# A change to a kernel

A Trainium2 kernel in raw Bass. Each change is traced through the code before it is run; then its result is given, and at the end why.

## The inputs

From the reference program:

~~~python
kernel_name = 'mk_flamingo_gated_d1_seqx_r8_0db9f5'
~~~

The reference program's inputs, by name, type and shape:

~~~text
x: float32 [32, 64, 512]
ctx_4096: float32 [32, 64, 512]
g_xattn: float32 [1]
g_ffn: float32 [1]
L0_xattn_Wq: float32 [512, 4096]
L0_xattn_Wk: float32 [512, 512]
L0_xattn_Wv: float32 [512, 512]
L0_xattn_Wo: float32 [4096, 512]
L0_ffn_router_w: float32 [512, 16]
L0_ffn_router_b: float32 [16]
L0_ffn_router_bias: float32 [16]
L0_ffn_ew1: float32 [16, 512, 128]
L0_ffn_eb1: float32 [16, 128]
L0_ffn_ew2: float32 [16, 512, 128]
L0_ffn_eb2: float32 [16, 128]
L0_ffn_ew3: float32 [16, 128, 512]
L0_ffn_eb3: float32 [16, 512]
L0_ffn_sw1: float32 [512, 256]
L0_ffn_sb1: float32 [256]
L0_ffn_sw2: float32 [512, 256]
L0_ffn_sb2: float32 [256]
L0_ffn_sw3: float32 [256, 512]
L0_ffn_sb3: float32 [512]
~~~

## The kernel

This version passes the check below. Parts that the changes do not touch are left out, as marked.

~~~python
from contextlib import ExitStack
import numpy as np
import concourse.bass as bass
import concourse.mybir as mybir
from concourse.alu_op_type import AluOpType as ALU
ACT = mybir.ActivationFunctionType
AX = mybir.AxisListType
F32 = mybir.dt.float32
F32R = mybir.dt.float32r
P = 128
BATCH = 32
SQ = 64
SC = 64
D = 512
C = D // P
DH = 128
NKV = 4
HG = 8
T = BATCH * SQ
TILES = T // P
OCTETS = T // 512
QUADS = T // 256
QB = 4
KEYS = SQ + SC
# ... lines 25 to 28 left out
SCALE = DH ** -0.5
LOWEST = -3.0e38
class Buffers:
    def __init__(self, nc, stack):
        self.nc, self.stack = nc, stack
    def sb(self, name, shape, dt=F32):
        return self.stack.enter_context(self.nc.sbuf_tensor(name, shape, dt))
    def ps(self, name, shape, dt=F32):
        return self.stack.enter_context(self.nc.psum_tensor(name, shape, dt))
    def sem(self, name):
        return self.stack.enter_context(self.nc.semaphore(name))
def f32(ap):
    return ap.bitcast(F32)
def first(i):
    return isinstance(i, int) and i == 0
def three_pass(pe, out, w_hi, w_lo, x_hi, x_lo, first, last):
    pe.matmul(out, w_hi, x_hi, start=first, stop=False)
    pe.matmul(out, w_lo, x_hi, start=False, stop=False)
    return pe.matmul(out, w_hi, x_lo, start=False, stop=last)
# ... lines 48 to 53 stand in the diff
        kv_raw = b.sb("kv_raw", [P, 2, C, D])
        wk_hi = b.sb("wk_hi", [P, C, D], F32R)
# ... lines 56 to 65 stand in the diff
        std = b.sb("std", [P, TILES])
        rstd = b.sb("rstd", [P, TILES])
        gates = b.sb("gates", [P, 2])
# ... lines 69 to 78 stand in the diff
        gains_made = b.sem("gains_made")
        stats_made = b.sem("stats_made")
        meanvar_made = b.sem("meanvar_made")
        std_made = b.sem("std_made")
        rstd_made = b.sem("rstd_made")
        normed_made = b.sem("normed_made")
        kv_hi_made = b.sem("kv_hi_made")
        kv_lo_made = b.sem("kv_lo_made")
# ... lines 87 to 143 stand in the diff
            pool.memset(ones[:], 1.0).then_inc(consts_made, 1)
            pool.memset(eps[:], EPS).then_inc(consts_made, 1)
            pool.wait_ge(consts_made, 3)
            pool.affine_select(out=ident[:], in_=ident[:], compare_op=ALU.not_equal, fill=1.0, base=0,
                               pattern=[[-1, P]], channel_multiplier=1).then_inc(consts_made, 1)
            for i, name in enumerate(("g_xattn", "g_ffn")):
                src = a[name].rearrange("(a b) -> a b", a=1).to_broadcast([P, 1])
                pool.dma_start(gates[:, i:i + 1], src).then_inc(gates_in, 16)
        @block.scalar
        def _(act):
# ... lines 154 to 204 stand in the diff
                for n in range(lo, hi):
                    dve.bn_stats(stats[:, n, :], y[:, n, :]).then_inc(stats_made, 1)
                for n in range(lo, hi):
                    dve.wait_ge(stats_made, n + 1)
                    dve.bn_aggr(mean_var[:, n, :], stats[:, n, :]).then_inc(meanvar_made, 1)
# ... lines 210 to 331 stand in the diff
        octet(t, t, 0)
    with eng.Fori(1, NKV) as g:
        octet(4 * g - 1, 3, g)
        octet(4 * g, 0, g)
        with eng.Fori(1, 3) as o:
            octet(4 * g + o, o, g)
    octet(15, 3, NKV)
STEPS = NKV * BATCH
class Step:
# ... lines 341 to 346 left out
        self.quad = 2 * t + 1 + j // 4
        self.query = not plain or self.quad < STEPS // 4
        self.out = not plain or 3 <= self.m < STEPS + 3
        self.half = (j + 1) % 2
# ... lines 351 to 355 left out
    def at_least(self, m):
        return not isinstance(self.t, int) or self.m >= m
def stage_two(nc, a, common, scratch):
    y, ident, gain = common["y"], common["ident"], common["gain_attn"]
    with ExitStack() as stack:
        b = Buffers(nc, stack)
        wq_hi = b.sb("wq_hi", [P, C, HG * DH], F32R)
        wq_lo = b.sb("wq_lo", [P, C, HG * DH], F32R)
        wo_hi = b.sb("wo_hi", [P, HG, D], F32R)
        wo_lo = b.sb("wo_lo", [P, HG, D], F32R)
        w_raw = [b.sb(f"w_raw{i}", [P, 1024]) for i in range(2)]
# ... lines 367 to 378 stand in the diff
        p_hi = b.sb("p_hi", [KEYS, 512], F32R)
        p_lo = b.sb("p_lo", [KEYS, 512], F32R)
        zeros = b.sb("zeros", [P, 1, D])
        o_hi = [b.sb(f"o_hi{i}", [P, HG, P], F32R) for i in range(2)]
        o_lo = [b.sb(f"o_lo{i}", [P, HG, P], F32R) for i in range(2)]
        ps_q = [b.ps(f"ps_q{i}", [P, 512]) for i in range(2)]
        ps_s = b.ps("ps_s", [P, 4, 2, KEYS])
        ps_p = b.ps("ps_p", [KEYS, 4, P])
        ps_o = b.ps("ps_o", [P, HG, SQ])
# ... lines 388 to 395 stand in the diff
        w_lo_made = b.sem("w_lo_made")
        queries = b.sem("queries")
        q_hi_made = b.sem("q_hi_made")
        q_lo_made = b.sem("q_lo_made")
        scored = b.sem("scored")
# ... lines 401 to 405 left out
        p_made = b.sem("p_made")
# ... lines 407 to 409 left out
        weighted = b.sem("weighted")
# ... lines 411 to 436 left out
        def _(sp):
            def load_piece(g, i):
                if not (first(g) and i < 2):
                    sp.wait_ge(w_lo_made, PIECES * g + i - 1)
                src = wq_v[g, :, :, 256 * i:256 * i + 256] if i < 4 else wo_v[g, :, 2 * i - 8:2 * i - 6, :]
# ... lines 442 to 487 stand in the diff
            over_octets(sp, octet)
            sp.wait_ge(cleared, 16 * STEPS // 8)
        @block.gpsimd
# ... lines 491 to 493 left out
        def _(act):
            def split_piece(g, i):
                act.wait_ge(raw_in[i % 2], 16 * (4 * g + i // 2 + 1))
                if not first(g):
                    if i < 4:
                        act.wait_ge(queries, 32 * g - 4 + i + 1)
                    else:
                        act.wait_ge(halves, 32 * g - 1 + (i - 4) // 2)
                act.activation(piece_of(wq_hi, wo_hi, i), piece_raw(i), ACT.Copy).then_inc(w_hi_made, 1)
            def query_hi(quad, quad_parity, p):
                act.wait_ge(queries, 4 * quad + p + 1)
                if p == 0 and not (isinstance(quad, int) and quad < 2):
# ... lines 506 to 511 stand in the diff
                    act.wait_ge(scored, m + 1)
                    if s.at_least(1):
                        act.wait_ge(folded, m)
                    act.activation(s_cross[:], ps_s[:, :, 1], ACT.Copy).then_inc(cross_copied, 1)
                if s.pv:
                    act.wait_ge(p_turned, m)
                    if s.at_least(2):
                        act.wait_ge(weighted, m - 1)
# ... lines 520 to 529 stand in the diff
                    act.wait_ge(weighted, m)
                    if j % 2 == 1 and s.at_least(5):
                        act.wait_ge(halves, m - 3)
# ... lines 533 to 538 stand in the diff
            for i in range(4):
# ... lines 540 to 545 stand in the diff
        @block.vector
        def _(dve):
            def split_piece(g, i):
                dve.wait_ge(w_hi_made, PIECES * g + i + 1)
                dve.tensor_tensor(piece_of(wq_lo, wo_lo, i), piece_raw(i), f32(piece_of(wq_hi, wo_hi, i)),
                                  ALU.subtract).then_inc(w_lo_made, 1)
            def query_lo(quad, quad_parity, p):
                dve.wait_ge(q_hi_made, 4 * quad + p + 1)
# ... lines 554 to 559 stand in the diff
                                         op0=ALU.mult, op1=ALU.add).then_inc(added, 1)
            def step(s, o, g):
# ... lines 562 to 567 stand in the diff
                if s.pv:
                    dve.wait_ge(p_hi_made, m)
                    dve.tensor_tensor(p_lo[:], ps_p[:].rearrange("k i t -> k (i t)"), f32(p_hi[:]),
                                      ALU.subtract).then_inc(p_lo_made, 1)
                if s.add:
                    tile = 4 * o + (j - 5) // 2
                    add_pair(s, tile % TILES if isinstance(tile, int) else tile)
                if s.scores:
                    dve.wait_ge(exp_made, m + 1)
                    dve.reciprocal(rsums[:], sums[:]).then_inc(rsums_made, 1)
# ... lines 578 to 584 stand in the diff
                    dve.tensor_tensor(o_lo[s.last_parity][:, :, s.last_token], ps_o[:],
# ... lines 586 to 591 stand in the diff
            for i in range(4):
# ... lines 593 to 598 stand in the diff
            add_pair(Step(16, 3), TILES - 1)
        @block.tensor
        def _(pe):
            def project_queries(quad, quad_parity, p, h):
                for c in range(C):
                    n = slice((2 * p + h) * DH, (2 * p + h + 1) * DH)
                    last = three_pass(pe, ps_q[p % 2][:, 256 * h:256 * h + 256], wq_hi[:, c, n], wq_lo[:, c, n],
                                      xt[quad_parity][:, 0, c, :], xt[quad_parity][:, 1, c, :],
                                      c == 0, c == C - 1)
                if h == 1:
                    last.then_inc(queries, 1)
            def score(s):
# ... lines 611 to 617 stand in the diff
                k = kt[quad_parity]
                for i in range(4):
                    heads = slice(2 * i, 2 * i + 2)
                    pe.matmul(ps_s[:, i], q_hi[quad_parity][:, batch, heads].rearrange("p h t -> p (h t)"),
                              k[:, :, batch], start=True, stop=False)
                    last = pe.matmul(ps_s[:, i, 0], q_lo[quad_parity][:, batch, heads].rearrange("p h t -> p (h t)"),
                                     k[:, 0, batch], start=False, stop=True)
                last.then_inc(scored, 1)
# ... lines 626 to 632 stand in the diff
                v = vt[quad_parity]
                three_pass(pe, ps_o[:].rearrange("p h t -> p (h t)"), v[:, batch, 0], v[:, batch, 1], p_hi[:], p_lo[:],
                           True, True).then_inc(weighted, 1)
            def project_out(s, o, g):
# ... lines 637 to 642 left out
                for h in range(4 * s.half, 4 * s.half + 4):
                    last = three_pass(pe, ps_y[:], o_hi[s.pair_parity][:, h, :], o_lo[s.pair_parity][:, h, :],
                                      wo_hi[:, h, :], wo_lo[:, h, :], h == 0, h == HG - 1)
                last.then_inc(halves, 1)
            def turn(s):
                pe.wait_ge(p_made, s.m)
                if s.at_least(2):
                    pe.wait_ge(p_lo_made, s.m - 1)
                for i in range(4):
                    last = pe.transpose(ps_p[:, i], p_sb[:, i], ident[:])
                last.then_inc(p_turned, 1)
            def step(s, o, g):
                t, m, j = s.t, s.m, s.j
                last_octet = isinstance(o, int) and o == 3
                p, quad_parity = j % 4, (1 + j // 4) % 2
# ... lines 658 to 661 left out
                if s.query:
                    if p == 0:
                        pe.wait_ge(xt_in[quad_parity], 16 * (t + 1 + j // 4))
                    if last_octet and j >= 4:
                        pe.wait_ge(w_lo_made, PIECES * g + p + 1)
                    pe.wait_ge(q_lo_made, 4 * s.quad + p - 1)
# ... lines 668 to 683 left out
SLOT = 256
SLOTS = (2 * T + E * (SLOT - 1)) // SLOT
ROOM = -(-SLOTS // 2) * 2
class SharedHalf:
    def __init__(self, b, half, ps_up, ps_down, y, moe):
        self.half, self.ps_up, self.ps_down, self.y, self.moe = half, ps_up, ps_down, y, moe
# ... lines 690 to 713 left out
    def act_split(self, act):
        act.wait_ge(self.raw_in, 48)
        act.activation(self.w_hi[:], self.w_raw, ACT.Copy).then_inc(self.w_hi_made, 1)
    def act_job(self, act, o):
# ... lines 718 to 721 left out
        act.activation(self.silu[r], self.ps_up[2 * r][:], ACT.Silu,
                       bias=self.moe["shared_bias"][:, 0, self.half:self.half + 1]).then_inc(self.silu_made, 1)
# ... lines 724 to 726 left out
        act.activation(self.h_hi[r][:], self.h_sb[r], ACT.Copy).then_inc(self.h_hi_made, 1)
    def dve_split(self, dve):
        dve.wait_ge(self.w_hi_made, 1)
        dve.tensor_tensor(self.w_lo[:], self.w_raw, f32(self.w_hi[:]), ALU.subtract).then_inc(self.w_lo_made, 1)
    def dve_h(self, dve, o):
# ... lines 732 to 735 left out
        dve.scalar_tensor_tensor(out=self.h_sb[r], in0=self.ps_up[2 * r + 1][:],
                                 scalar=self.moe["shared_bias"][:, 1, self.half:self.half + 1],
                                 in1=self.silu[r], op0=ALU.add, op1=ALU.mult).then_inc(self.h_made, 1)
        dve.wait_ge(self.h_hi_made, o + 1)
        dve.tensor_tensor(self.h_lo[r][:], self.h_sb[r], f32(self.h_hi[r][:]),
                          ALU.subtract).then_inc(self.h_lo_made, 1)
    def dve_add(self, dve, o, gain, combined=None):
        for i in range(4):
# ... lines 744 to 747 left out
            dve.scalar_tensor_tensor(out=self.y[:, n, :], in0=self.ps_down[i][:], scalar=gain[:],
                                     in1=self.y[:, n, :], op0=ALU.mult, op1=ALU.add).then_inc(self.y_added, 1)
    def pe_up(self, pe, o):
# ... lines 751 to 756 left out
        for k in range(2):
            for c in range(C):
                n = slice(INTER * c, INTER * c + INTER)
                last = three_pass(pe, self.ps_up[2 * r + k][:], self.w_hi[:, k, n], self.w_lo[:, k, n],
# ... lines 761 to 786 left out
def route(nc, a, common, scratch, moe):
    y, ident, gain, ones_r = common["y"], common["ident"], common["gain_ffn"], common["ones_r"]
    x_hi, x_lo = moe["x_hi"], moe["x_lo"]
    with ExitStack() as stack:
        b = Buffers(nc, stack)
        stats = b.sb("stats3", [P, TILES, 6])
        mean_var = b.sb("mean_var3", [P, TILES, 2])
        std = b.sb("std3", [P, TILES])
        rstd = b.sb("rstd3", [P, TILES])
        eps = b.sb("eps3", [P, 1])
        normed = b.sb("normed3", [P, TILES, D])
# ... lines 798 to 820 left out
        before = b.sb("before", [P, E, E])
# ... lines 822 to 845 left out
        ps_t = [bank[:].rearrange("p (c t) -> p c t", c=C) for bank in banks[0:2]]
# ... lines 847 to 854 left out
        consts_made = b.sem("consts3_made")
# ... lines 856 to 858 left out
        rstd_made = b.sem("rstd3_made")
        normed_made = b.sem("normed3_made")
# ... lines 861 to 930 left out
        def _(act):
# ... lines 932 to 939 left out
            def std_of(o):
                act.wait_ge(meanvar_made, 4 * o + 4)
                tiles = slice(4 * o, 4 * o + 4)
                act.activation(std[:, tiles], mean_var[:, tiles, 1], ACT.Sqrt, bias=eps[:]).then_inc(std_made, 1)
# ... lines 944 to 970 left out
        def _(dve):
            def stats_of(lo, hi):
                for n in range(lo, hi):
                    dve.bn_stats(stats[:, n, :], y[:, n, :]).then_inc(stats_made, 1)
                for n in range(lo, hi):
                    dve.wait_ge(stats_made, n + 1)
                    dve.bn_aggr(mean_var[:, n, :], stats[:, n, :]).then_inc(meanvar_made, 1)
            def normalise(n):
                dve.tensor_scalar(normed[:, n, :], y[:, n, :], mean_var[:, n, 0:1], rstd[:, n:n + 1],
                                  ALU.subtract, ALU.mult).then_inc(normed_made, 1)
# ... lines 981 to 992 left out
            def rstd_of(o):
                tiles = slice(4 * o, 4 * o + 4)
                dve.wait_ge(std_made, o + 1)
                dve.reciprocal(rstd[:, tiles], std[:, tiles]).then_inc(rstd_made, 1)
                dve.wait_ge(rstd_made, o + 1)
# ... lines 998 to 1183 left out
    y, ident, gain = common["y"], common["ident"], common["gain_ffn"]
# ... lines 1185 to 1199 left out
        ps_t = [bank[:].rearrange("p (c t) -> p c t", c=C) for bank in banks[0:2]]
# ... lines 1201 to 1203 left out
        x_in = [b.sem(f"slot_x_in{i}") for i in range(2)]
# ... lines 1205 to 1434 left out
def program(nc, a, out):
    scratch = {
# ... lines 1437 to 1439 left out
        "slots_x": nc.dram_tensor("slots_x", (ROOM * SLOT, D), F32, kind="Internal").ap(),
        "slots_y": nc.dram_tensor("slots_y", (SLOTS * SLOT, D), F32, kind="Internal").ap(),
# ... lines 1442 to 1446 left out
            "ident": b.sb("ident", [P, P]),
            "ones_r": b.sb("ones_r", [P, P], F32R),
# ... lines 1449 to 1468 left out
~~~

## The check

Each version is built for the chip and then run in the instruction-level simulator with its race detector on. The run must end, and the outputs must be finite and agree with the reference within bounds. A version can fail by a data race, a semaphore race, a deadlock, NaN or inf, wrong values, a read of memory that it has not written, or a refusal by the build. The simulator fills memory that was never written with NaN and refuses most reads of bytes that still belong to an earlier tile.

## Change 1, to the kernel above

~~~diff
--- before.py
+++ after.py
@@ -48,6 +48,8 @@
 def stage_one(nc, a, common, scratch):
     y, ident, ones_r = common["y"], common["ident"], common["ones_r"]
     gain_attn, gain_ffn = common["gain_attn"], common["gain_ffn"]
+    scratch["k_full"] = nc.dram_tensor("k_full", (NKV, QUADS, P, QB * KEYS), F32, kind="Internal").ap()
+    scratch["v_full"] = nc.dram_tensor("v_full", (NKV, QUADS, KEYS, QB, DH), F32, kind="Internal").ap()
     with ExitStack() as stack:
         b = Buffers(nc, stack)
         ctx_raw = b.sb("ctx_raw", [P, 4, D])
@@ -56,10 +58,10 @@
         wk_lo = b.sb("wk_lo", [P, C, D], F32R)
         wv_hi = b.sb("wv_hi", [P, C, D], F32R)
         wv_lo = b.sb("wv_lo", [P, C, D], F32R)
-        tok_hi = b.sb("tok_hi", [P, 2, C, 512], F32R)
-        tok_lo = b.sb("tok_lo", [P, 2, C, 512], F32R)
-        k_out = [b.sb(f"k_out{i}", [P, 2, 2, QB, KEYS], F32R) for i in range(2)]
-        v_out = [b.sb(f"v_out{i}", [P, NKV, 2, DH], F32R) for i in range(2)]
+        tok_hi = [b.sb(f"tok_hi{i}", [P, 2, C, 512], F32R) for i in range(2)]
+        tok_lo = [b.sb(f"tok_lo{i}", [P, 2, C, 512], F32R) for i in range(2)]
+        k_out = [b.sb(f"k_out{i}", [P, 2, QB, KEYS]) for i in range(NKV)]
+        v_out = [b.sb(f"v_out{i}", [P, NKV, DH]) for i in range(4)]
         normed = [b.sb(f"normed{i}", [P, D]) for i in range(2)]
         stats = b.sb("stats", [P, TILES, 6])
         mean_var = b.sb("mean_var", [P, TILES, 2])
@@ -69,10 +71,11 @@
         eps = b.sb("eps", [P, 1])
         ones = b.sb("ones", [P, P])
         ps_t = [b.ps(f"ps_t{i}", [P, C, P]) for i in range(2)]
-        ps_a = [b.ps(f"ps_a{i}", [P, 512]) for i in range(2)]
-        x_in = b.sem("x_in")
-        ctx_in = b.sem("ctx_in")
-        kv_in = b.sem("kv_in")
+        ps_v = [b.ps(f"ps_v{i}", [P, 512]) for i in range(2)]
+        ps_k = [b.ps(f"ps_k{i}", [P, 512]) for i in range(2)]
+        x_in = [b.sem(f"x_in{i}") for i in range(OCTETS)]
+        ctx_in = [b.sem(f"ctx_in{i}") for i in range(2)]
+        kv_in = [b.sem(f"kv_in{i}") for i in range(4)]
         gates_in = b.sem("gates_in")
         consts_made = b.sem("consts_made")
         ones_copied = b.sem("ones_copied")
@@ -87,57 +90,61 @@
         transposed = b.sem("transposed")
         tok_hi_made = b.sem("tok_hi_made")
         tok_lo_made = b.sem("tok_lo_made")
-        projected = b.sem("projected")
-        out_hi_made = b.sem("out_hi_made")
-        out_lo_made = b.sem("out_lo_made")
-        k_stored = [b.sem(f"k_stored{i}") for i in range(2)]
-        v_stored = [b.sem(f"v_stored{i}") for i in range(2)]
-        x_stored = b.sem("x_stored")
+        v_done = b.sem("v_done")
+        k_done = b.sem("k_done")
+        v_copied = b.sem("v_copied")
+        k_copied = b.sem("k_copied")
+        k_stored = [b.sem(f"k_stored{i}") for i in range(NKV)]
+        v_stored = [b.sem(f"v_stored{i}") for i in range(4)]
+        x_stored = [b.sem(f"x_stored{i}") for i in range(2)]
         x_v = a["x"].rearrange("b s d -> (b s) d").rearrange("(o i p) d -> o p i d", i=4, p=P)
         ctx_v = a["ctx_4096"].rearrange("b s d -> (b s) d").rearrange("(o i p) d -> o p i d", i=4, p=P)
+        weights = [a[name].rearrange("(c p) n -> p c n", p=P) for name in ("L0_xattn_Wv", "L0_xattn_Wk")]
         UNITS = 8
-        JOBS = 16
+        def half_of(w, piece):
+            return w[:, 2 * (piece % 2):2 * (piece % 2) + 2]
         block = stack.enter_context(nc.Block())
         @block.sync
         def _(sp):
-            sp.dma_start(kv_raw[:, 0], a["L0_xattn_Wv"].rearrange("(c p) n -> p c n", p=P)).then_inc(kv_in, 16)
-            sp.dma_start(ctx_raw[:], ctx_v[0]).then_inc(ctx_in, 16)
-            sp.dma_start(y[:, 0:4, :], x_v[0]).then_inc(x_in, 16)
-            sp.wait_ge(kv_in, 16)
-            sp.dma_start(kv_raw[:, 1], a["L0_xattn_Wk"].rearrange("(c p) n -> p c n", p=P)).then_inc(kv_in, 16)
+            def load_kv(piece):
+                sp.dma_start(half_of(kv_raw[:, piece // 2], piece),
+                             half_of(weights[piece // 2], piece)).then_inc(kv_in[piece], 16)
+            sp.dma_start(ctx_raw[:, 0], ctx_v[0][:, 0]).then_inc(ctx_in[0], 16)
+            load_kv(0)
+            load_kv(1)
+            sp.dma_start(y[:, 0:4, :], x_v[0]).then_inc(x_in[0], 16)
+            sp.dma_start(ctx_raw[:, 1:4], ctx_v[0][:, 1:4]).then_inc(ctx_in[1], 16)
+            load_kv(2)
+            load_kv(3)
             for o in range(1, OCTETS):
-                sp.wait_ge(x_in, 16 * o)
-                sp.dma_start(y[:, 4 * o:4 * o + 4, :], x_v[o]).then_inc(x_in, 16)
-            def octet(o, more):
+                sp.dma_start(y[:, 4 * o:4 * o + 4, :], x_v[o]).then_inc(x_in[o], 16)
+            for o in range(OCTETS):
                 for u in range(UNITS):
                     src, i = u % 2, u // 2
-                    if u == 7:
-                        if more:
-                            sp.wait_ge(transposed, UNITS * o + 7)
-                            sp.dma_start(ctx_raw[:], ctx_v[o + 1]).then_inc(ctx_in, 16)
-                    sp.wait_ge(out_lo_made, JOBS * o + u + 1)
+                    if u == 7 and o + 1 < OCTETS:
+                        sp.wait_ge(transposed, UNITS * o + 7)
+                        sp.dma_start(ctx_raw[:, 0], ctx_v[o + 1][:, 0]).then_inc(ctx_in[0], 16)
+                        sp.dma_start(ctx_raw[:, 1:4], ctx_v[o + 1][:, 1:4]).then_inc(ctx_in[1], 16)
+                    sp.wait_ge(v_copied, UNITS * o + u + 1)
                     for bb in range(2):
                         batch = (i % 2) * 2 + bb
-                        dst = scratch["v"][:, 2 * o + i // 2, src * 64:src * 64 + 64, batch]
-                        sp.dma_start(dst.rearrange("g t h d -> t g (h d)"),
-                                     f32(v_out[u % 2][64 * bb:64 * bb + 64]).rearrange("t g h d -> t g (h d)")
-                                     ).then_inc(v_stored[u % 2], 16)
-                for half in range(2):
-                    for s, tok in enumerate((tok_hi, tok_lo)):
-                        sp.dma_start(scratch["x"][2 * o + half, :, s],
-                                     f32(tok[:, 1, :, 256 * half:256 * half + 256])).then_inc(x_stored, 16)
+                        dst = scratch["v_full"][:, 2 * o + i // 2, src * 64:src * 64 + 64, batch]
+                        sp.dma_start(dst.rearrange("g t d -> t g d"),
+                                     v_out[u % 4][64 * bb:64 * bb + 64]).then_inc(v_stored[u % 4], 16)
+                    if u in (4, 7):
+                        half = u // 7
+                        for s, tok in enumerate((tok_hi[o % 2], tok_lo[o % 2])):
+                            sp.dma_start(scratch["x"][2 * o + half, :, s],
+                                         f32(tok[:, 1, :, 256 * half:256 * half + 256])).then_inc(x_stored[o % 2], 16)
                 for g in range(NKV):
-                    sp.wait_ge(out_lo_made, JOBS * o + UNITS + 2 * g + 2)
-                    sp.dma_start(scratch["k"][g, bass.ds(2 * o, 2)].rearrange("q p n -> p q n"),
-                                 f32(k_out[g % 2][:]).rearrange("p q h b k -> p q (h b k)")
-                                 ).then_inc(k_stored[g % 2], 16)
-            with sp.Fori(0, OCTETS - 1) as o:
-                octet(o, True)
-            octet(OCTETS - 1, False)
+                    sp.wait_ge(k_copied, UNITS * o + 2 * g + 2)
+                    sp.dma_start(scratch["k_full"][g, 2 * o:2 * o + 2].rearrange("q p n -> p q n"),
+                                 k_out[g][:].rearrange("p q b k -> p q (b k)")).then_inc(k_stored[g], 16)
+            for i in range(4):
+                sp.wait_ge(k_stored[i], 16 * OCTETS)
+                sp.wait_ge(v_stored[i], 16 * 4 * OCTETS)
             for i in range(2):
-                sp.wait_ge(k_stored[i], 16 * OCTETS * NKV // 2)
-                sp.wait_ge(v_stored[i], 16 * OCTETS * UNITS)
-            sp.wait_ge(x_stored, 16 * 4 * OCTETS)
+                sp.wait_ge(x_stored[i], 16 * 2 * OCTETS)
         @block.gpsimd
         def _(pool):
             pool.memset(ident[:], 0.0).then_inc(consts_made, 1)
@@ -154,51 +161,44 @@
             def std_of(lo, hi):
                 act.wait_ge(meanvar_made, hi)
                 act.activation(std[:, lo:hi], mean_var[:, lo:hi, 1], ACT.Sqrt, bias=eps[:]).then_inc(std_made, 1)
-            def split_hi(i, hi):
-                act.wait_ge(kv_in, 16 * (i + 1))
-                act.activation(hi[:], kv_raw[:, i], ACT.Copy, scale=(1.0, SCALE)[i]).then_inc(kv_hi_made, 1)
+            def split_hi(piece, hi):
+                act.wait_ge(kv_in[piece], 16)
+                act.activation(half_of(hi, piece), half_of(kv_raw[:, piece // 2], piece), ACT.Copy,
+                               scale=(1.0, SCALE)[piece // 2]).then_inc(kv_hi_made, 1)
+            def tok(o, u):
+                src, i = u % 2, u // 2
+                act.wait_ge(transposed, UNITS * o + u + 1)
+                if u == 0 and o >= 2:
+                    act.wait_ge(x_stored[o % 2], 64)
+                act.activation(tok_hi[o % 2][:, src, :, i * P:(i + 1) * P], ps_t[u % 2][:],
+                               ACT.Copy).then_inc(tok_hi_made, 1)
+            def v_copy(o, u):
+                n = UNITS * o + u
+                act.wait_ge(v_done, n + 1)
+                if n >= 4:
+                    act.wait_ge(v_stored[u % 4], 32 * (n // 4))
+                act.activation(v_out[u % 4][:], ps_v[u % 2][:].rearrange("p (g d) -> p g d", g=NKV),
+                               ACT.Copy).then_inc(v_copied, 1)
+            tok(0, 0)
             split_hi(0, wv_hi)
-            def octet(o):
-                def tok(u):
-                    src, i = u % 2, u // 2
-                    act.wait_ge(transposed, UNITS * o + u + 1)
-                    if u == 0 and not first(o):
-                        act.wait_ge(x_stored, 64 * o)
-                    act.activation(tok_hi[:, src, :, i * P:(i + 1) * P], ps_t[u % 2][:],
-                                   ACT.Copy).then_inc(tok_hi_made, 1)
-                def v_job(u):
-                    act.wait_ge(projected, JOBS * o + u + 1)
-                    if not (first(o) and u < 2):
-                        act.wait_ge(v_stored[u % 2], 32 * (4 * o + u // 2))
-                    act.activation(v_out[u % 2][:, :, 0, :], ps_a[u % 2][:].rearrange("p (g d) -> p g d", g=NKV),
-                                   ACT.Copy).then_inc(out_hi_made, 1)
-                tok(0)
-                if first(o):
-                    act.wait_ge(consts_made, 4)
+            split_hi(1, wv_hi)
+            std_of(0, 4)
+            act.wait_ge(consts_made, 4)
+            act.activation(ones_r[:], ones[:], ACT.Copy).then_inc(ones_copied, 1)
+            for o in range(OCTETS):
+                for u in range(UNITS):
+                    if u + 1 < UNITS:
+                        tok(o, u + 1)
+                    v_copy(o, u)
+                    if o == 0 and u in (1, 2):
+                        split_hi(1 + u, wk_hi)
+                if o == 0:
+                    std_of(4, TILES)
                     act.wait_ge(gates_in, 32)
                     act.activation(gain_attn[:], gates[:, 0:1], ACT.Tanh).then_inc(gains_made, 1)
                     act.activation(gain_ffn[:], gates[:, 1:2], ACT.Tanh).then_inc(gains_made, 1)
-                    act.activation(ones_r[:], ones[:], ACT.Copy).then_inc(ones_copied, 1)
-                    std_of(0, 4)
-                    split_hi(1, wk_hi)
-                for u in range(1, UNITS):
-                    tok(u)
-                    v_job(u - 1)
-                v_job(UNITS - 1)
-                if first(o):
-                    std_of(4, TILES)
-                for g in range(NKV):
-                    for src in range(2):
-                        job = UNITS + 2 * g + src
-                        act.wait_ge(projected, JOBS * o + job + 1)
-                        if src == 0 and not (first(o) and g < 2):
-                            act.wait_ge(k_stored[g % 2], 16 * (2 * o + g // 2))
-                        act.activation(k_out[g % 2][:, :, 0, :, 64 * src:64 * src + 64],
-                                       ps_a[job % 2][:].rearrange("p (q b t) -> p q b t", q=2, b=QB),
-                                       ACT.Copy).then_inc(out_hi_made, 1)
-            octet(0)
-            with act.Fori(1, OCTETS) as o:
-                octet(o)
+                if o + 1 < OCTETS:
+                    tok(o + 1, 0)
         @block.vector
         def _(dve):
             def stats_of(lo, hi):
@@ -210,122 +210,111 @@
             def rstd_of(lo, hi, count):
                 dve.wait_ge(std_made, count)
                 dve.reciprocal(rstd[:, lo:hi], std[:, lo:hi]).then_inc(rstd_made, 1)
-            def split_low(i, lo, hi):
-                dve.wait_ge(kv_hi_made, i + 1)
-                dve.scalar_tensor_tensor(out=lo[:].rearrange("p c n -> p (c n)"),
-                                         in0=kv_raw[:, i].rearrange("p c n -> p (c n)"), scalar=(1.0, SCALE)[i],
-                                         in1=f32(hi[:]).rearrange("p c n -> p (c n)"),
+                dve.wait_ge(rstd_made, count)
+            def split_low(piece, lo, hi):
+                dve.wait_ge(kv_hi_made, piece + 1)
+                dve.scalar_tensor_tensor(out=half_of(lo, piece), in0=half_of(kv_raw[:, piece // 2], piece),
+                                         scalar=(1.0, SCALE)[piece // 2], in1=f32(half_of(hi, piece)),
                                          op0=ALU.mult, op1=ALU.subtract).then_inc(kv_lo_made, 1)
-            def normalise(o, i):
-                if not (first(o) and i < 2):
-                    dve.wait_ge(transposed, UNITS * o + 2 * i - 2)
-                n = 4 * o + i
-                n = slice(n, n + 1) if first(o) else bass.ds(n, 1)
-                dve.tensor_scalar(normed[i % 2][:], y[:, n, :].squeeze(1), mean_var[:, n, 0],
-                                  rstd[:, n], ALU.subtract, ALU.mult).then_inc(normed_made, 1)
-            def octet(o):
-                def tok_low(u):
-                    src, i = u % 2, u // 2
-                    dve.wait_ge(tok_hi_made, UNITS * o + u + 1)
-                    dve.tensor_tensor(tok_lo[:, src, :, i * P:(i + 1) * P], ps_t[u % 2][:],
-                                      f32(tok_hi[:, src, :, i * P:(i + 1) * P]),
-                                      ALU.subtract).then_inc(tok_lo_made, 1)
-                def v_low(u):
-                    dve.wait_ge(out_hi_made, JOBS * o + u + 1)
-                    dve.tensor_tensor(v_out[u % 2][:, :, 1, :], ps_a[u % 2][:].rearrange("p (g d) -> p g d", g=NKV),
-                                      f32(v_out[u % 2][:, :, 0, :]), ALU.subtract).then_inc(out_lo_made, 1)
-                if first(o):
-                    split_low(0, wv_lo, wv_hi)
-                    tok_low(0)
-                    dve.wait_ge(x_in, 16)
-                    stats_of(0, 4)
-                    rstd_of(0, 4, 1)
-                    dve.wait_ge(rstd_made, 1)
-                normalise(o, 0)
-                normalise(o, 1)
-                if first(o):
-                    split_low(1, wk_lo, wk_hi)
-                else:
-                    tok_low(0)
-                for u in range(1, UNITS):
-                    tok_low(u)
+            def normalise(n):
+                if n >= 2:
+                    dve.wait_ge(transposed, 2 * n - 2)
+                dve.tensor_scalar(normed[n % 2][:], y[:, n, :], mean_var[:, n, 0:1],
+                                  rstd[:, n:n + 1], ALU.subtract, ALU.mult).then_inc(normed_made, 1)
+            def tok_low(o, u):
+                src, i = u % 2, u // 2
+                dve.wait_ge(tok_hi_made, UNITS * o + u + 1)
+                dve.tensor_tensor(tok_lo[o % 2][:, src, :, i * P:(i + 1) * P], ps_t[u % 2][:],
+                                  f32(tok_hi[o % 2][:, src, :, i * P:(i + 1) * P]),
+                                  ALU.subtract).then_inc(tok_lo_made, 1)
+            def k_copy(o, job):
+                g, src = job // 2, job % 2
+                dve.wait_ge(k_done, UNITS * o + job + 1)
+                if src == 0 and o:
+                    dve.wait_ge(k_stored[g], 16 * o)
+                dve.tensor_copy(k_out[g][:, :, :, 64 * src:64 * src + 64],
+                                ps_k[job % 2][:].rearrange("p (q b t) -> p q b t", q=2, b=QB)).then_inc(k_copied, 1)
+            tok_low(0, 0)
+            split_low(0, wv_lo, wv_hi)
+            split_low(1, wv_lo, wv_hi)
+            dve.wait_ge(x_in[0], 16)
+            stats_of(0, 4)
+            rstd_of(0, 4, 1)
+            normalise(0)
+            normalise(1)
+            for o in range(OCTETS):
+                for u in range(UNITS):
+                    if u + 1 < UNITS:
+                        tok_low(o, u + 1)
                     if u in (1, 3):
-                        normalise(o, 2 + u // 2)
-                    v_low(u - 1)
-                    if first(o) and u < 7:
-                        if u % 2:
-                            dve.wait_ge(x_in, 16 * (u // 2 + 2))
-                        stats_of(2 + 2 * u, 4 + 2 * u)
-                v_low(UNITS - 1)
-                if first(o):
+                        normalise(4 * o + 2 + u // 2)
+                    if o == 0 and u in (1, 2):
+                        split_low(1 + u, wk_lo, wk_hi)
+                    if o == 0 and u >= 2:
+                        if u % 2 == 0:
+                            dve.wait_ge(x_in[u // 2], 16)
+                        stats_of(2 * u, 2 * u + 2)
+                if o == 0:
                     rstd_of(4, TILES, 2)
-                    dve.wait_ge(rstd_made, 2)
-                for g in range(NKV):
-                    for src in range(2):
-                        job = UNITS + 2 * g + src
-                        keys = slice(64 * src, 64 * src + 64)
-                        dve.wait_ge(out_hi_made, JOBS * o + job + 1)
-                        for q in range(2):
-                            last = dve.tensor_tensor(
-                                k_out[g % 2][:, q, 1, :, keys],
-                                ps_a[job % 2][:, 256 * q:256 * q + 256].rearrange("p (b t) -> p b t", b=QB),
-                                f32(k_out[g % 2][:, q, 0, :, keys]), ALU.subtract)
-                        last.then_inc(out_lo_made, 1)
-            octet(0)
-            with dve.Fori(1, OCTETS) as o:
-                octet(o)
+                for job in range(UNITS):
+                    k_copy(o, job)
+                    if o + 1 < OCTETS and job in (0, 1):
+                        normalise(4 * o + 4 + job)
+                    if o + 1 < OCTETS and job == 4:
+                        tok_low(o + 1, 0)
         @block.tensor
         def _(pe):
             pe.wait_ge(consts_made, 4)
-            def octet(o):
-                def transposes(u):
-                    src, i = u % 2, u // 2
-                    if u == 0:
-                        pe.wait_ge(ctx_in, 16 * (o + 1))
-                    if src == 1:
-                        pe.wait_ge(normed_made, 4 * o + i + 1)
-                    if not (first(o) and u < 2):
-                        pe.wait_ge(tok_lo_made, UNITS * o + u - 1)
-                    tile = normed[i % 2] if src else ctx_raw[:, i, :]
-                    for c in range(C):
-                        last = pe.transpose(ps_t[u % 2][:, c, :], tile[:, c * P:(c + 1) * P], ident[:])
-                    last.then_inc(transposed, 1)
-                def free_ps_a(job):
-                    if not (first(o) and job < 2):
-                        pe.wait_ge(out_lo_made, JOBS * o + job - 1)
-                def v_job(u):
-                    src, i = u % 2, u // 2
-                    if first(o) and u == 0:
-                        pe.wait_ge(kv_lo_made, 1)
-                    pe.wait_ge(tok_lo_made, UNITS * o + u + 1)
-                    free_ps_a(u)
-                    for c in range(C):
-                        t = slice(i * P, (i + 1) * P)
-                        last = three_pass(pe, ps_a[u % 2][:], tok_hi[:, src, c, t], tok_lo[:, src, c, t],
-                                          wv_hi[:, c, :], wv_lo[:, c, :], c == 0, c == C - 1)
-                    last.then_inc(projected, 1)
-                transposes(0)
-                if first(o):
-                    v_job(0)
-                for u in range(1, UNITS):
-                    transposes(u)
-                    if not (first(o) and u == 1):
-                        v_job(u - 1)
-                v_job(UNITS - 1)
-                if first(o):
-                    pe.wait_ge(kv_lo_made, 2)
-                for g in range(NKV):
-                    for src in range(2):
-                        job = UNITS + 2 * g + src
-                        free_ps_a(job)
-                        for c in range(C):
-                            n = slice(g * DH, (g + 1) * DH)
-                            last = three_pass(pe, ps_a[job % 2][:], wk_hi[:, c, n], wk_lo[:, c, n],
-                                              tok_hi[:, src, c, :], tok_lo[:, src, c, :], c == 0, c == C - 1)
-                        last.then_inc(projected, 1)
-            octet(0)
-            with pe.Fori(1, OCTETS) as o:
-                octet(o)
+            def transposes(o, u):
+                src, i = u % 2, u // 2
+                n = UNITS * o + u
+                if src == 0:
+                    pe.wait_ge(ctx_in[min(i, 1)], 16 * (o + 1))
+                else:
+                    pe.wait_ge(normed_made, 4 * o + i + 1)
+                if n >= 2:
+                    pe.wait_ge(tok_lo_made, n - 1)
+                tile = normed[i % 2] if src else ctx_raw[:, i, :]
+                for c in range(C):
+                    last = pe.transpose(ps_t[u % 2][:, c, :], tile[:, c * P:(c + 1) * P], ident[:])
+                last.then_inc(transposed, 1)
+            def v_job(o, u):
+                src, i = u % 2, u // 2
+                n = UNITS * o + u
+                pe.wait_ge(tok_lo_made, n + 1)
+                if n >= 2:
+                    pe.wait_ge(v_copied, n - 1)
+                for c in range(C):
+                    if n == 0 and c % 2 == 0:
+                        pe.wait_ge(kv_lo_made, 1 + c // 2)
+                    t = slice(i * P, (i + 1) * P)
+                    last = three_pass(pe, ps_v[u % 2][:], tok_hi[o % 2][:, src, c, t], tok_lo[o % 2][:, src, c, t],
+                                      wv_hi[:, c, :], wv_lo[:, c, :], c == 0, c == C - 1)
+                last.then_inc(v_done, 1)
+            def k_job(o, job):
+                g, src = job // 2, job % 2
+                n = UNITS * o + job
+                if n >= 2:
+                    pe.wait_ge(k_copied, n - 1)
+                for c in range(C):
+                    d = slice(g * DH, (g + 1) * DH)
+                    last = three_pass(pe, ps_k[job % 2][:], wk_hi[:, c, d], wk_lo[:, c, d],
+                                      tok_hi[o % 2][:, src, c, :], tok_lo[o % 2][:, src, c, :], c == 0, c == C - 1)
+                last.then_inc(k_done, 1)
+            transposes(0, 0)
+            for o in range(OCTETS):
+                for u in range(UNITS):
+                    if u + 1 < UNITS and not (o == 0 and u == 0):
+                        transposes(o, u + 1)
+                    v_job(o, u)
+                    if o == 0 and u == 0:
+                        transposes(0, 1)
+                if o == 0:
+                    pe.wait_ge(kv_lo_made, 4)
+                for job in range(UNITS):
+                    if o + 1 < OCTETS and job == 5:
+                        transposes(o + 1, 0)
+                    k_job(o, job)
 def over_octets(eng, octet):
     octet(0, 0, 0)
     with eng.Fori(1, 3) as t:
@@ -367,12 +356,13 @@
         xt = [b.sb(f"xt{i}", [P, 2, C, 256], F32R) for i in range(2)]
         kt = [b.sb(f"kt{i}", [P, 2, QB, KEYS], F32R) for i in range(2)]
         vt = [b.sb(f"vt{i}", [KEYS, QB, 2, DH], F32R) for i in range(2)]
+        kt_raw = b.sb("kt_raw", [P, QB, KEYS])
+        vt_raw = b.sb("vt_raw", [KEYS, QB, DH])
         q_hi = [b.sb(f"q_hi{i}", [P, QB, HG, SQ], F32R) for i in range(2)]
         q_lo = [b.sb(f"q_lo{i}", [P, QB, HG, SQ], F32R) for i in range(2)]
         s_cross = b.sb("s_cross", [P, 4, KEYS])
         s_sb = b.sb("s_sb", [P, 4, KEYS])
         nmax = b.sb("nmax", [P, 4])
-        e_sb = b.sb("e_sb", [P, 4, KEYS])
         sums = b.sb("sums", [P, 4])
         rsums = b.sb("rsums", [P, 4])
         p_sb = b.sb("p_sb", [P, 4, KEYS])
@@ -388,8 +378,12 @@
         ps_y = b.ps("ps_y", [P, 512])
         raw_in = [b.sem(f"raw_in{i}") for i in range(2)]
         xt_in = [b.sem(f"xt_in{i}") for i in range(2)]
-        kt_in = [b.sem(f"kt_in{i}") for i in range(2)]
-        vt_in = [b.sem(f"vt_in{i}") for i in range(2)]
+        kt_in = b.sem("kt_in")
+        vt_in = b.sem("vt_in")
+        k_hi_made = b.sem("k_hi_made")
+        k_lo_made = b.sem("k_lo_made")
+        v_hi_made = b.sem("v_hi_made")
+        v_lo_made = b.sem("v_lo_made")
         zeros_made = b.sem("zeros_made")
         cleared = b.sem("cleared")
         w_hi_made = b.sem("w_hi_made")
@@ -442,46 +436,45 @@
                 sp.dma_start(piece_raw(i), src).then_inc(raw_in[i % 2], 16)
             def load_xt(quad_in_head, parity):
                 sp.dma_start(f32(xt[parity][:]), scratch["x"][quad_in_head]).then_inc(xt_in[parity], 16)
-            def load_kt(g, quad_in_head, parity):
-                sp.dma_start(f32(kt[parity][:]).rearrange("p h b k -> p (h b k)"),
-                             scratch["k"][g, quad_in_head]).then_inc(kt_in[parity], 16)
-            def load_vt(g, quad_in_head, parity):
-                sp.dma_start(f32(vt[parity][:]), scratch["v"][g, quad_in_head]).then_inc(vt_in[parity], 16)
+            def load_kt(g, quad_in_head):
+                sp.dma_start(kt_raw[:].rearrange("p b k -> p (b k)"), scratch["k_full"][g, quad_in_head]).then_inc(kt_in, 16)
+            def load_vt(g, quad_in_head):
+                sp.dma_start(vt_raw[:], scratch["v_full"][g, quad_in_head]).then_inc(vt_in, 16)
             for i in range(PIECES):
                 load_piece(0, i)
                 if i == 0:
                     load_xt(0, 0)
                 if i == 3:
-                    load_kt(0, 0, 0)
+                    load_kt(0, 0)
                     load_xt(1, 1)
-                    load_vt(0, 0, 0)
+                    load_vt(0, 0)
+                if i == 5:
+                    sp.wait_ge(k_lo_made, 1)
+                    load_kt(0, 1)
+                    sp.wait_ge(v_lo_made, 1)
+                    load_vt(0, 1)
             def octet(t, o, g):
                 for half in range(2):
                     q = 2 * t + half
-                    if isinstance(t, int) and q == QUADS * NKV - 1:
+                    if isinstance(t, int) and q + 2 >= QUADS * NKV:
                         break
-                    wraps = isinstance(o, int) and o == 3 and half == 1
-                    next_quad = 0 if wraps else 2 * o + half + 1
-                    head = g - 1 if isinstance(o, int) and o == 3 and not wraps else g
+                    fetches = not isinstance(t, int)
                     after = (2 * o + half + 2) % 8 if isinstance(o, int) else 2 * o + half + 2
-                    if not (isinstance(t, int) and q + 2 >= QUADS * NKV):
-                        sp.wait_ge(queries, 4 * q + 4)
-                        load_xt(after, half)
-                    if not first(q):
-                        sp.wait_ge(scored, 4 * q)
-                    load_kt(head, next_quad, 1 - half)
-                    if not first(q):
-                        sp.wait_ge(weighted, 4 * q)
-                    load_vt(head, next_quad, 1 - half)
-                    if half == 0 and isinstance(o, int) and o == 3 and not isinstance(t, int):
-                        for i in range(4):
+                    sp.wait_ge(queries, 4 * q + 4)
+                    load_xt(after, half)
+                    if fetches and half == 0 and isinstance(o, int) and o == 3:
+                        load_piece(g, 0)
+                        load_piece(g, 1)
+                    sp.wait_ge(k_lo_made, q + 2)
+                    load_kt(g, after)
+                    if fetches and half == 0 and isinstance(o, int):
+                        for i in (2, 3) if o == 3 else (6, 7):
                             load_piece(g, i)
-                    if half == 1 and isinstance(o, int) and o == 3 and not isinstance(t, int):
+                    sp.wait_ge(v_lo_made, q + 2)
+                    load_vt(g, after)
+                    if fetches and half == 1 and isinstance(o, int) and o == 3:
                         load_piece(g, 4)
                         load_piece(g, 5)
-                    if half == 0 and isinstance(o, int) and o == 0 and not isinstance(t, int):
-                        load_piece(g, 6)
-                        load_piece(g, 7)
                 if first(t):
                     sp.wait_ge(zeros_made, 1)
                 sp.dma_start(slots_v[t], zeros[:].to_broadcast([P, PER_OCTET, D])).then_inc(cleared, 16)
@@ -506,6 +499,16 @@
                     act.wait_ge(scored, 4 * quad - 4)
                 act.activation(by_heads(q_hi[quad_parity], p), ps_q[p % 2][:].rearrange("p (h b t) -> p h b t", h=2, b=QB),
                                ACT.Copy).then_inc(q_hi_made, 1)
+            def keys_hi(quad, quad_parity):
+                act.wait_ge(kt_in, 16 * (quad + 1))
+                if not (isinstance(quad, int) and quad < 2):
+                    act.wait_ge(scored, 4 * quad - 4)
+                act.activation(kt[quad_parity][:, 0], kt_raw[:], ACT.Copy).then_inc(k_hi_made, 1)
+            def values_hi(quad, quad_parity):
+                act.wait_ge(vt_in, 16 * (quad + 1))
+                if not (isinstance(quad, int) and quad < 2):
+                    act.wait_ge(weighted, 4 * quad - 4)
+                act.activation(vt[quad_parity][:, :, 0], vt_raw[:], ACT.Copy).then_inc(v_hi_made, 1)
             def step(s, o, g):
                 m, j = s.m, s.j
                 if s.scores:
@@ -520,10 +523,8 @@
                     act.activation(p_hi[:], ps_p[:].rearrange("k i t -> k (i t)"), ACT.Copy).then_inc(p_hi_made, 1)
                 if s.scores:
                     act.wait_ge(max_made, m + 1)
-                    if s.at_least(1):
-                        act.wait_ge(p_made, m)
                     for i in range(4):
-                        last = act.activation(e_sb[:, i], s_sb[:, i], ACT.Exp, bias=nmax[:, i:i + 1],
+                        last = act.activation(s_sb[:, i], s_sb[:, i], ACT.Exp, bias=nmax[:, i:i + 1],
                                               accum_out=sums[:, i:i + 1])
                     last.then_inc(exp_made, 1)
                 if s.pv:
@@ -533,6 +534,10 @@
                     act.activation(o_hi[s.last_parity][:, :, s.last_token], ps_o[:], ACT.Copy).then_inc(o_hi_made, 1)
                 if s.query:
                     query_hi(s.quad, (1 + j // 4) % 2, j % 4)
+                    if j % 4 == 1:
+                        keys_hi(s.quad, (1 + j // 4) % 2)
+                    if j % 4 == 2:
+                        values_hi(s.quad, (1 + j // 4) % 2)
                 for i in splits_at(s.t, o, j):
                     split_piece(g, i)
             split_piece(0, 0)
@@ -540,6 +545,8 @@
                 if i < 3:
                     split_piece(0, i + 1)
                 query_hi(0, 0, i)
+            keys_hi(0, 0)
+            values_hi(0, 0)
             over_octets(act, lambda t, o, g: [step(Step(t, j), o, g) for j in range(8)])
             for j in range(3):
                 step(Step(16, j), 0, NKV)
@@ -554,6 +561,14 @@
                 dve.tensor_tensor(by_heads(q_lo[quad_parity], p),
                                   ps_q[p % 2][:].rearrange("p (h b t) -> p h b t", h=2, b=QB),
                                   f32(by_heads(q_hi[quad_parity], p)), ALU.subtract).then_inc(q_lo_made, 1)
+            def keys_low(quad, quad_parity):
+                dve.wait_ge(k_hi_made, quad + 1)
+                dve.tensor_tensor(kt[quad_parity][:, 1], kt_raw[:], f32(kt[quad_parity][:, 0]),
+                                  ALU.subtract).then_inc(k_lo_made, 1)
+            def values_low(quad, quad_parity):
+                dve.wait_ge(v_hi_made, quad + 1)
+                dve.tensor_tensor(vt[quad_parity][:, :, 1], vt_raw[:], f32(vt[quad_parity][:, :, 0]),
+                                  ALU.subtract).then_inc(v_lo_made, 1)
             def add_pair(s, tile):
                 dve.wait_ge(halves, s.m - 3)
                 dve.scalar_tensor_tensor(out=y[:, tile, :], in0=ps_y[:], scalar=gain[:], in1=y[:, tile, :],
@@ -562,6 +577,8 @@
                 m, j = s.m, s.j
                 if s.scores:
                     dve.wait_ge(cross_copied, m + 1)
+                    if s.at_least(1):
+                        dve.wait_ge(p_made, m)
                     dve.tensor_tensor(s_sb[:], ps_s[:, :, 0], s_cross[:], ALU.add).then_inc(folded, 1)
                     dve.wait_ge(folded, m + 1)
                     dve.tensor_reduce(nmax[:], s_sb[:], AX.X, ALU.max, negate=True).then_inc(max_made, 1)
@@ -578,7 +595,7 @@
                     dve.wait_ge(rsums_made, m + 1)
                     if s.at_least(1):
                         dve.wait_ge(p_turned, m)
-                    dve.tensor_tensor(p_sb[:], e_sb[:], rsums[:].unsqueeze(2).to_broadcast([P, 4, KEYS]),
+                    dve.tensor_tensor(p_sb[:], s_sb[:], rsums[:].unsqueeze(2).to_broadcast([P, 4, KEYS]),
                                       ALU.mult).then_inc(p_made, 1)
                 if s.pv:
                     dve.wait_ge(o_hi_made, m)
@@ -586,6 +603,10 @@
                                       f32(o_hi[s.last_parity][:, :, s.last_token]), ALU.subtract).then_inc(o_lo_made, 1)
                 if s.query:
                     query_lo(s.quad, (1 + j // 4) % 2, j % 4)
+                    if j % 4 == 1:
+                        keys_low(s.quad, (1 + j // 4) % 2)
+                    if j % 4 == 2:
+                        values_low(s.quad, (1 + j // 4) % 2)
                 for i in splits_at(s.t, o, j):
                     split_piece(g, i)
             split_piece(0, 0)
@@ -593,6 +614,8 @@
                 if i < 3:
                     split_piece(0, i + 1)
                 query_lo(0, 0, i)
+            keys_low(0, 0)
+            values_low(0, 0)
             over_octets(dve, lambda t, o, g: [step(Step(t, j), o, g) for j in range(8)])
             for j in range(3):
                 step(Step(16, j), 0, NKV)
@@ -611,7 +634,7 @@
                 t, m, j = s.t, s.m, s.j
                 batch, quad_parity = j % 4, j // 4
                 if batch == 0:
-                    pe.wait_ge(kt_in[quad_parity], 16 * (t + 1))
+                    pe.wait_ge(k_lo_made, 2 * t + quad_parity + 1)
                     pe.wait_ge(q_lo_made, 8 * t + 4 * quad_parity + 4)
                 if s.at_least(1):
                     pe.wait_ge(folded, m)
@@ -626,7 +649,7 @@
             def weigh(s):
                 batch, quad_parity = (s.j - 1) % 4, ((s.j - 1) // 4) % 2
                 if batch == 0:
-                    pe.wait_ge(vt_in[quad_parity], 16 * (s.t + 1))
+                    pe.wait_ge(v_lo_made, (s.m - 1) // 4 + 1 if isinstance(s.t, int) else 2 * s.t + (s.j - 1) // 4 + 1)
                 pe.wait_ge(p_lo_made, s.m)
                 if s.at_least(2):
                     pe.wait_ge(o_lo_made, s.m - 1)
~~~

### Trace

1. Hunks in order.
   - Stage one adds DRAM `k_full` and `v_full`, and doubles `tok_hi`/`tok_lo`. `k_out` becomes 4 F32 tiles and `v_out` 4. Banks are `ps_t`, `ps_v` and `ps_k` (6 in all). Semaphores are split per load, and stores move to `v_copied`/`k_copied`.
   - SP loads Wv/Wk in halves and ctx in two parts. All octets are unrolled.
   - ACT makes token highs and V copies. DVE makes token lows and K copies. PE splits into `v_job`/`k_job`, with the next octet's first transpose before K job 5.
   - Stage two adds `kt_raw`, `vt_raw` and four split semaphores, drops `e_sb` (Exp in place in `s_sb`), and reorders loads. PE waits change to `k_lo_made`/`v_lo_made`.

2. Space.
   - Stage one: ctx 8, kv_raw 16, weights 32, tok 64, k_out 16, v_out 8, normed 4 and y 32 make 180 KiB, plus about 2 of small tiles.
   - Stage two: wq/wo 64, w_raw 8, xt 16, kt 8, vt 8, raws 4, q 32, s_cross, s_sb and p_sb 6, p_hi/p_lo 4, zeros 2, o 16 and y 32 make 200, plus about 1. The Trainium skill's SBUF page gives about 208 KiB usable. Both fit, and stage two grows by only 2 KiB.

3. First stage-one trip.
   - PE transposes ctx tile 0 after `ctx_in[0]`=16. ACT `tok(0, 0)` and DVE `tok_low(0, 0)` follow, then weight halves 0 and 1. `v_job(0, 0)` waits `kv_lo_made` 1 at c=0 and 2 at c=2, which matches `half_of` (c 0-1, then 2-3).
   - Unit 1 needs `normed_made` 1. DVE normalises tiles 0 and 1 before its loop, and its statistics need only `x_in[0]` and ACT's `std_of(0, 4)`, which stands before ACT's `tok(0, 1)`. No cycle.

4. Does `std_of(0, 4)` read `eps` before its memset, now that `act.wait_ge(consts_made, 4)` comes after it? ACT has already passed `tok(0, 0)`, which waits `transposed` 1. PE transposes only after `pe.wait_ge(consts_made, 4)`, and that count includes the eps memset. Ordered through PE.

5. PSUM reuse.
   - Unit n writes `ps_t[n%2]` after `tok_lo_made` n-1, so unit n-2 has been read by ACT and then by DVE.
   - `v_job` n waits `v_copied` n-1, and `k_job` n waits `k_copied` n-1. At n=8 both ask for 7, which covers job 6, the last user. ACT alone reads `ps_v` and DVE alone reads `ps_k`, so no two readers share a bank.

6. Are tok buffers overwritten too early? `tok(2, 0)` writes buffer 0 after `transposed` 17, issued by PE after every octet 0 V and K job. The tensor engine page says matmuls complete in program order. Its stores are covered by `x_stored[0]` ≥ 64 (two halves by two tensors by 16). Octet 3 does the same on parity 1, and the final 128 agrees. The x stores at u=4 follow `v_copied` 8o+5, hence `tok_lo_made` 8o+5 through PE: tiles 0 and 1 are ready. At u=7 all are.

7. Output slots. `v_copy` n waits `v_stored[u%4]` ≥ 32*(n//4): n=4 gives 32, n=8 gives 64, n=31 gives 224. Each use adds 32, and the last total is 256 = 16*4*4. `k_copy` waits 16*o with one store per octet, final 64. No store of the next use can be in flight when a full count is awaited.

8. Normalise and statistics. `normalise(n)` waits `transposed` 2n-2, exactly after unit 2(n-2)+1. Tiles 4 and 5 come in octet 0's K loop, after `rstd_of(4, TILES, 2)` with its self-wait. `stats_of` at u=2..7 covers tiles 4 to 15, with `x_in[1]`, `[2]` and `[3]` waited at u=2, 4 and 6.

9. Octet boundary. PE `transposes(1, 0)` needs `ctx_in[0]` 32. SP issues that after `transposed` 7, once the last ctx tile is read, so neither ctx part is overwritten early. DVE reaches `tok_low(1, 0)` after K copy 4. PE needs only `k_copied` 3 for K job 4, then transposes, and K job 5 needs 4. ACT is past octet 0 by then. No cycle.

10. Layouts. `v_full` indexed gives g,t,d turned into t,g,d against `[64, NKV, DH]`. `k_full` gives q,p,512 turned into p,q,512. 512 tokens split as q2, b4, t64. The new names are written before stage two, and SP waits for all k, v and x stores.

11. Stage two raw tiles.
   - `kt_raw` for quad q+2 is loaded after `k_lo_made` q+2, meaning quad q+1 was split by ACT and then by DVE. `kt_in` therefore has one load in flight and quad n means 16(n+1). V is alike.
   - `keys_hi` at j=1 has quad 2t+1 and waits `scored` 8t = m-1. At j=5, quad 2t+2 waits 8t+4 = m-1. Both cover quad-2's four batches. `values_hi` at j=2 needs `weighted` m-2, already passed by ACT's `weighted` m.
   - Prelude quad 0 plus quads 1 to 31 make 32 splits. Loads: 2 in the prelude plus q=0..29, also 32.

12. PE side. `score` waits 2t+j//4+1. `weigh` at j=1 waits 2t+1 and at j=5 waits 2t+2. With integer t=0, m=5 gives 2. The quads agree. Head index: at o=3, t=4g-1, `after` is 0 or 1 and g is already the next head. Octet 15 breaks at q=30.

13. Can SP order deadlock?
   - Prelude: piece 5 needs `w_lo_made` 4, and pieces 0 to 3 are split before `keys_hi(0, 0)`. Then K 1 and V 1 load, before step 1 needs them.
   - At t=4g-1: pieces 0 and 1 precede the `k_lo_made` 8g wait, met at step 1. Pieces 2 and 3 need splits 0 and 1, which PE demands at j=4 and 5. V for quad 8g is needed at j=6.
   - Pieces 4 and 5 load after `v_lo_made` 8g+1 (j=6), while their splits need `halves` 32g-1, a later step. Pieces 6 and 7 follow `k_lo_made` 8g+2 at step 32g+1, while their splits need `halves` 32g.
   - The body of `splits_at` is left out; these printed waits leave no visible cycle.

14. Exp in place. Was ACT's removed `p_made` wait guarding `sums` too? DVE now waits `p_made` m before writing `s_sb`, then raises `max_made` m+1, which ACT awaits before Exp. DVE's earlier reciprocal precedes `p_made` m. So `s_sb` and `sums` are both free, and `p_sb` reads `s_sb` after `exp_made` m+1.

15. Operands. The raw tiles are F32 in SBUF. Highs and lows are written as F32R by ACT and DVE. DVE and ACT read PSUM with one PSUM input each, and GpSimd touches none.

16. Weighing. No fault was found. The riskiest accesses are the in-place Exp, closed by `dve.wait_ge(p_made, m)` ahead of `max_made`, and the single `kt_raw`, closed by `sp.wait_ge(k_lo_made, q + 2)`. The remaining doubt is the unprinted split schedule against the new load order. The forecast is a pass.

Verdict before the run: it passes the check (chance of passing: 86 in 100).

### Result

The version passed the check. It also gave the right result on a Trainium2 chip.

## Why change 1 passed

A near version deadlocked:

~~~text
DeadlockException: Deadlock detected!
simulate(): machine quiescent with 9 timeline(s) still parked — deadlock:
  Core 0: DVE waits for ACT, ACT waits for SP, SP waits for DVE.
  The program has branches, so an instruction said to be still to come may never run.
  Core 0: DVE is stuck at I-3234 (TensorTensor, kernel.py:565): k_hi_made (Sem144) is 1 and must be >= 2. ACT I-2088 (Activation, kernel.py:505) would add 1, but ACT is stuck at it; 10 more instructions would add to it.
[cut]
~~~

From that version to this one:

~~~diff
--- before.py
+++ after.py
@@ -449,8 +449,9 @@
                     load_xt(1, 1)
                     load_vt(0, 0)
-            sp.wait_ge(k_lo_made, 1)
-            load_kt(0, 1)
-            sp.wait_ge(v_lo_made, 1)
-            load_vt(0, 1)
+                if i == 5:
+                    sp.wait_ge(k_lo_made, 1)
+                    load_kt(0, 1)
+                    sp.wait_ge(v_lo_made, 1)
+                    load_vt(0, 1)
             def octet(t, o, g):
                 for half in range(2):
~~~

The easiest place to break was SP's opening order. `load_piece(0, i)` waits `w_lo_made` i-1, so piece 5 needs 4, which the prelude splits of pieces 0 to 3 supply. Pieces 6 and 7 need 5 and 6, and so the splits of pieces 4 and 5, which belong to later steps. The next key split, `keys_low` at j=1 of octet 0, needs `k_hi_made` 2. ACT gives that only after `kt_in` 32, meaning after `load_kt(0, 1)`.

The line `if i == 5:` issues that load before SP waits on pieces 6 and 7. The load's own wait, `k_lo_made` 1, is met by `keys_low(0, 0)` in the prelude.

The near version loaded quad 1 after the whole piece loop. Its message shows DVE at `k_hi_made` 1 of 2, ACT waiting for SP and SP for DVE. SP's instruction is cut off; likely it stood at piece 6 or 7 on `w_lo_made`, whose next increments lie behind the stuck DVE. The body of `splits_at` is left out, so which of the two is open. The rule comes from the code's waits and in-order instruction streams, and the message confirms the cycle. The near version on a chip: not run.

The trace in hindsight. Step 13 decided it, through the prelude: piece 5 needs only `w_lo_made` 4, and K 1 and V 1 load there. It did not test initial pieces 6 and 7, which need 5 and 6 and at least one of which is why the position matters. Its words "before step 1 needs them" are false for V 1: K 1 is split at step 1, V 1 at step 2. No other false number was found on recount. Step 13 also rested on the left-out `splits_at`; the pass settles that open doubt for this schedule in the simulator, and the chip run gave the right result.

To carry over. When a load is added to an issuing queue that also waits for consumers to free slots, check that it is issued before any wait whose increment lies behind that load's own consumer. Do this for the prelude as well as for the loop.
